# A change to a kernel

A Trainium2 kernel in Tile for eight cores. Each change is traced through the code before it is run; then its result is given, and at the end why.

## The reference

~~~python
import numpy as np
import jax
import jax.numpy as jnp
def _softmax(x, axis=-1):
    return jax.nn.softmax(x, axis=axis)
def _gelu(x):
    return jax.nn.gelu(x, approximate=True)
def _silu(x):
    return jax.nn.silu(x)
def _sigmoid(x):
    return jax.nn.sigmoid(x)
def _layernorm(x, axis=-1, eps=1e-05):
    m = jnp.mean(x, axis=axis, keepdims=True)
    v = jnp.var(x, axis=axis, keepdims=True)
    return (x - m) / jnp.sqrt(v + eps)
def _scatter_add(tgt, idx, src, axis=0):
    return tgt.at[idx].add(src)
def _segment_sum(src, seg, n):
    return jax.ops.segment_sum(src, seg, n)
kernel_name = 'mk_seq_preln_d1_jaxref_r8_322291'
def setup_float32(seed: int=0):
    np.random.seed(seed)
    _w = jnp.asarray
    def _L0_attn_setup():
        import jax, jax.numpy as jnp
        import numpy as np
        D_MODEL = 128
        NUM_HEADS = 16
        D_K = D_MODEL // NUM_HEADS
        MAX_LEN = 128
        BATCH = 8
        SEQ = 128
        key = jax.random.key(0)
        ks = jax.random.split(key, 12)
        s = 0.02
        inp = {'x': jax.random.normal(ks[0], (BATCH, SEQ, D_MODEL), dtype=jnp.float32), 'Wq': jax.random.normal(ks[1], (D_MODEL, D_MODEL), dtype=jnp.float32) * s, 'bq': jnp.zeros((D_MODEL,), dtype=jnp.float32), 'Wk': jax.random.normal(ks[2], (D_MODEL, D_MODEL), dtype=jnp.float32) * s, 'bk': jnp.zeros((D_MODEL,), dtype=jnp.float32), 'Wv': jax.random.normal(ks[3], (D_MODEL, D_MODEL), dtype=jnp.float32) * s, 'bv': jnp.zeros((D_MODEL,), dtype=jnp.float32), 'Wo': jax.random.normal(ks[4], (D_MODEL, D_MODEL), dtype=jnp.float32) * s, 'bo': jnp.zeros((D_MODEL,), dtype=jnp.float32), 'relative_k': jax.random.normal(ks[5], (2 * MAX_LEN - 1, D_K), dtype=jnp.float32), 'relative_v': jax.random.normal(ks[6], (2 * MAX_LEN - 1, D_K), dtype=jnp.float32)}
        return inp
    _L0_attn_in = _L0_attn_setup()
    def _L0_ffn_setup():
        import jax, jax.numpy as jnp
        import numpy as np
        TOP_K = 2
        def gelu(x):
            return jax.nn.gelu(x, approximate=False)
        key = jax.random.key(0)
        ks = jax.random.split(key, 6)
        B, L, D, H, E, S = (4, 256, 128, 256, 8, 2)
        sd = 0.02
        return {'x': jax.random.normal(ks[0], (B, L, D), dtype=jnp.float32), 'router_w': jax.random.normal(ks[1], (D, E), dtype=jnp.float32) * sd, 'router_b': jnp.zeros((E,), dtype=jnp.float32), 'w1': jax.random.normal(ks[2], (E, D, H), dtype=jnp.float32) * sd, 'b1': jnp.zeros((E, H), dtype=jnp.float32), 'w2': jax.random.normal(ks[3], (E, H, D), dtype=jnp.float32) * sd, 'b2': jnp.zeros((E, D), dtype=jnp.float32), 'sw1': jax.random.normal(ks[4], (S, D, H), dtype=jnp.float32) * sd, 'sb1': jnp.zeros((S, H), dtype=jnp.float32), 'sw2': jax.random.normal(ks[5], (S, H, D), dtype=jnp.float32) * sd, 'sb2': jnp.zeros((S, D), dtype=jnp.float32)}
    _L0_ffn_in = _L0_ffn_setup()
    _d = {'L0_attn_x': _L0_attn_in['x'], 'L0_attn_Wq': _L0_attn_in['Wq'], 'L0_attn_bq': _L0_attn_in['bq'], 'L0_attn_Wk': _L0_attn_in['Wk'], 'L0_attn_bk': _L0_attn_in['bk'], 'L0_attn_Wv': _L0_attn_in['Wv'], 'L0_attn_bv': _L0_attn_in['bv'], 'L0_attn_Wo': _L0_attn_in['Wo'], 'L0_attn_bo': _L0_attn_in['bo'], 'L0_attn_relative_k': _L0_attn_in['relative_k'], 'L0_attn_relative_v': _L0_attn_in['relative_v'], 'L0_ffn_router_w': _L0_ffn_in['router_w'], 'L0_ffn_router_b': _L0_ffn_in['router_b'], 'L0_ffn_w1': _L0_ffn_in['w1'], 'L0_ffn_b1': _L0_ffn_in['b1'], 'L0_ffn_w2': _L0_ffn_in['w2'], 'L0_ffn_b2': _L0_ffn_in['b2'], 'L0_ffn_sw1': _L0_ffn_in['sw1'], 'L0_ffn_sb1': _L0_ffn_in['sb1'], 'L0_ffn_sw2': _L0_ffn_in['sw2'], 'L0_ffn_sb2': _L0_ffn_in['sb2']}
    _x0 = _d['L0_attn_x']
    _d['L0_attn_x'] = jax.random.normal(jax.random.fold_in(jax.random.key(0), 1), (16, 512, 128), dtype=_x0.dtype)
    del _x0
    return _d
def reference_float32(L0_attn_x, L0_attn_Wq, L0_attn_bq, L0_attn_Wk, L0_attn_bk, L0_attn_Wv, L0_attn_bv, L0_attn_Wo, L0_attn_bo, L0_attn_relative_k, L0_attn_relative_v, L0_ffn_router_w, L0_ffn_router_b, L0_ffn_w1, L0_ffn_b1, L0_ffn_w2, L0_ffn_b2, L0_ffn_sw1, L0_ffn_sb1, L0_ffn_sw2, L0_ffn_sb2):
    def _L0_attn_ref(x, Wq, bq, Wk, bk, Wv, bv, Wo, bo, relative_k, relative_v):
        import jax, jax.numpy as jnp
        import numpy as np
        D_MODEL = 128
        NUM_HEADS = 16
        D_K = D_MODEL // NUM_HEADS
        MAX_LEN = 128
        BATCH = 8
        SEQ = 128
        B, L, D = x.shape
        H, dk = (NUM_HEADS, D_K)
        Q = (x @ Wq.T + bq).reshape(B, L, H, dk).transpose(0, 2, 1, 3)
        K = (x @ Wk.T + bk).reshape(B, L, H, dk).transpose(0, 2, 1, 3)
        V = (x @ Wv.T + bv).reshape(B, L, H, dk).transpose(0, 2, 1, 3)
        rel_pos = jnp.arange(L)[None, :] - jnp.arange(L)[:, None] + (MAX_LEN - 1)
        rel_k = relative_k[rel_pos]
        rel_v = relative_v[rel_pos]
        scale = 1.0 / np.sqrt(dk).astype(np.float32)
        scores = jnp.einsum('bhld,bhrd->bhlr', Q, K) * scale
        scores = scores + jnp.einsum('bhld,lrd->bhlr', Q, rel_k)
        attn = jax.nn.softmax(scores, axis=-1)
        out = jnp.einsum('bhlr,bhrd->bhld', attn, V)
        out = out + jnp.einsum('bhlr,lrd->bhld', attn, rel_v)
        out = out.transpose(0, 2, 1, 3).reshape(B, L, D)
        return out @ Wo.T + bo
    def _L0_ffn_ref(x, router_w, router_b, w1, b1, w2, b2, sw1, sb1, sw2, sb2):
        import jax, jax.numpy as jnp
        import numpy as np
        TOP_K = 2
        def gelu(x):
            return jax.nn.gelu(x, approximate=False)
        B, L, D = x.shape
        E = router_b.shape[0]
        S = sw1.shape[0]
        xf = x.reshape(-1, D)
        sh = gelu(jnp.einsum('nd,sdh->snh', xf, sw1) + sb1[:, None, :])
        shared_out = (jnp.einsum('snh,shd->nd', sh, sw2) + sb2.sum(0)) / S
        gates = xf @ router_w + router_b
        topv, topi = jax.lax.top_k(gates, TOP_K)
        probs = jax.nn.softmax(topv, axis=-1)
        comb = jnp.einsum('nke,nk->ne', jax.nn.one_hot(topi, E, dtype=xf.dtype), probs)
        h = gelu(jnp.einsum('nd,edh->enh', xf, w1) + b1[:, None, :])
        y = jnp.einsum('enh,ehd->end', h, w2) + b2[:, None, :]
        moe_out = jnp.einsum('ne,end->nd', comb, y)
        return (shared_out + moe_out).reshape(B, L, D)
    x = L0_attn_x
    x = x + _L0_attn_ref(_layernorm(x, axis=-1), L0_attn_Wq, L0_attn_bq, L0_attn_Wk, L0_attn_bk, L0_attn_Wv, L0_attn_bv, L0_attn_Wo, L0_attn_bo, L0_attn_relative_k, L0_attn_relative_v)
    x = x + _L0_ffn_ref(_layernorm(x, axis=-1), L0_ffn_router_w, L0_ffn_router_b, L0_ffn_w1, L0_ffn_b1, L0_ffn_w2, L0_ffn_b2, L0_ffn_sw1, L0_ffn_sb1, L0_ffn_sw2, L0_ffn_sb2)
    return x
_drawn_inputs = setup_float32
def setup_float32(seed=0):
    import zlib
    import numpy as np
    out = dict(_drawn_inputs(seed))
    spreads = {'L0_attn_bq': (0.0, 0.703),
     'L0_attn_bk': (0.0, 0.8),
     'L0_attn_bv': (0.0, 0.358),
     'L0_attn_bo': (0.0, 0.1),
     'L0_ffn_router_b': (0.0, 0.1),
     'L0_ffn_b1': (0.0, 0.688),
     'L0_ffn_b2': (0.0, 0.1),
     'L0_ffn_sb1': (0.0, 0.689),
     'L0_ffn_sb2': (0.0, 0.1)}
    factors = {'L0_attn_Wk': 8.0, 'L0_attn_Wv': 8.0}
    for name, (base, spread) in spreads.items():
        noise = np.random.default_rng([zlib.crc32(name.encode()), seed]).standard_normal(out[name].shape)
        drawn = base * np.exp(spread * noise) if base else spread * noise
        out[name] = jnp.asarray(drawn.astype(out[name].dtype))
    for name, factor in factors.items():
        out[name] = (out[name] * factor).astype(out[name].dtype)
    return out
def setup_inputs():
    return {k: jnp.asarray(v).astype(jnp.bfloat16) for k, v in setup_float32(0).items()}
def reference(**inputs):
    out = reference_float32(**{k: v.astype(jnp.float32) for k, v in inputs.items()})
    return jax.tree.map(lambda v: v.astype(jnp.bfloat16), out)
~~~

## The kernel

This version passes the check below.

~~~python
import math
import concourse.bass as bass
from concourse import mybir
from concourse.masks import make_identity
BF = mybir.dt.bfloat16
F32 = mybir.dt.float32
ACT = mybir.ActivationFunctionType
ALU = mybir.AluOpType
AX = mybir.AxisListType
ENG = mybir.EngineType
OFF = 505
UW = 1024
KW = 890
SCALE = 1.0 / math.sqrt(8.0)
def input_shard_spec():
    return {"L0_attn_x": ("core_a", None, None)}
def lstat(li):
    return 8 * (li // 2) + li % 2
def kernel(tc, ins, outs):
    nc = tc.nc
    PE, DVE, SC, PL, SP = nc.tensor, nc.vector, nc.scalar, nc.gpsimd, nc.sync
    out = outs[0]
    x = ins["L0_attn_x"]
    pid = nc.partition_id()
    q = pid % 4
    from contextlib import ExitStack
    es = ExitStack()
    with es:
        cst = es.enter_context(tc.sbuf_pool(name="cst", bufs=1))
        dram = es.enter_context(tc.tile_pool(name="dram", bufs=1, space=bass.MemoryType.DRAM))
        apool = es.enter_context(tc.sbuf_pool(name="apool", bufs=8))
        fes = ExitStack()
        fr = fes.enter_context(tc.sbuf_pool(name="fr", bufs=1))
        def mm(o, l, r, start, stop=True):
            return PE.matmul(o, l, r, start=start, stop=stop, skip_group_check=True)
        rk, rv = ins["L0_attn_relative_k"], ins["L0_attn_relative_v"]
        xt = fr.tile([128, 4, 8, 128], BF, name="xt")
        xv = x.rearrange("b (c p) d -> c p b d", p=128)
        wnat = fr.tile([128, 4, 128], BF, name="wnat")
        brow = cst.tile([2, 128], BF, name="brow")
        rkn = fr.tile([128, 2, 8], BF, name="rkn")
        def row(n):
            return ins[n].rearrange("(o d) -> o d", o=1)
        for hf in range(2):
            SP.dma_start(out=xt[:, 0, 4 * hf:4 * hf + 4], in_=xv[0, :, 4 * hf:4 * hf + 4])
        SC.dma_start(out=rkn[:, 0, :], in_=rk[0:128, :])
        SC.dma_start(out=rkn[0:127, 1, :], in_=rk[128:255, :])
        SC.dma_start(out=wnat[:, 2, :], in_=ins["L0_attn_Wv"][:, :])
        SP.dma_start(out=wnat[:, 0, :], in_=ins["L0_attn_Wk"][:, :])
        SP.dma_start(out=wnat[:, 1, :], in_=ins["L0_attn_Wq"][:, :])
        SP.dma_start(out=brow[0:1, :], in_=row("L0_attn_bq"))
        SP.dma_start(out=brow[1:2, :], in_=row("L0_attn_bv"))
        for c in range(1, 4):
            SP.dma_start(out=xt[:, c], in_=xv[c])
        SP.dma_start(out=wnat[:, 3, :], in_=ins["L0_attn_Wo"][:, :])
        QL = cst.tile([128, 3, 8, 8, 8, 4], BF, name="QL")
        ones = cst.tile([128, 8], BF, name="ones")
        DVE.memset(ones[:], 1.0)
        warm = cst.tile([128, 8], F32, name="warm")
        SC.activation(warm[:], ones[:], ACT.Exp)
        neghalf = cst.tile([128, 8], F32, name="neghalf")
        DVE.memset(neghalf[:], -0.5)
        euler = cst.tile([128, 8], F32, name="euler")
        DVE.memset(euler[:], math.e)
        ident = cst.tile([128, 128], BF, name="ident")
        make_identity(nc, ident[:])
        for c in range(3):
            DVE.memset(QL[:, c].rearrange("p l k b i -> p (l k b i)"), 0.0)
        wbase = 6 - 2 * q
        early = cst.tile([128, 4], BF, name="early")
        ql0 = QL[:, 0].rearrange("p l k b i -> p (l k b i)")
        DVE.tensor_copy(early[:, 0:1], ql0[:, bass.ds(wbase, 1)])
        DVE.tensor_copy(early[:, 1:2], ql0[:, bass.ds(q, 1)])
        extv = dram.tile([1024, 9], BF, name="extv")
        PL.dma_start(out=extv[0:129, 0:8], in_=rv[0:1, :].broadcast_to([129, 8]))
        PL.dma_start(out=extv[129:384, 0:8], in_=rv[:, :])
        PL.dma_start(out=extv[384:639, 0:8], in_=rv[:, :])
        PL.dma_start(out=extv[639:1024, 0:8], in_=rv[254:255, :].broadcast_to([385, 8]))
        PL.dma_start(out=extv[:, 8:9].rearrange("(p s) o -> p s o", p=128), in_=ones[:].unsqueeze(2))
        wbase = 6 - 2 * q
        maskh = cst.tile([128, 8], F32, name="maskh")
        DVE.tensor_reduce(maskh[:], ident[:].rearrange("p (f k d) -> p k f d", f=2, k=8), AX.XY, ALU.add)
        maskg = cst.tile([128, 4], F32, name="maskg")
        DVE.tensor_reduce(maskg[:], ident[:].rearrange("p (j g d) -> p g j d", j=4, g=4), AX.XY, ALU.add)
        selb = cst.tile([128, 8, 128], BF, name="selb")
        def build_selb():
            idv = ident[:].rearrange("p (f b k) -> p b f k", f=2, b=8)
            for b in range(8):
                PL.tensor_copy(selb[:, b, :].rearrange("p (m d) -> p m d", d=8).rearrange("p (f k) d -> p f k d", f=2),
                               idv[:, b].unsqueeze(3).broadcast_to([128, 2, 8, 8]))
        psS = es.enter_context(tc.psum_pool(name="psS", bufs=3))
        psA = es.enter_context(tc.psum_pool(name="psA", bufs=1))
        def ps2(dt=F32, n=1024):
            return psS.tile([128, n], dt, name="S")
        flip = [0]
        def ps1(dt=F32):
            flip[0] ^= 1
            return psA.tile([128, 512 if dt is F32 else 1024], dt, name="av" if flip[0] else "ar")
        wT = cst.tile([128, 4, 128], BF, name="wT")
        wc = fr.tile([128, 3, 128], BF, name="wc")
        wnm = fr.tile([128, 3], F32, name="wnm")
        wj = fr.tile([128, 128], BF, name="wj")
        bcol = cst.tile([128, 2], F32, name="bcol")
        bvt = cst.tile([128, 128], BF, name="bvt")
        bob2 = cst.tile([128, 128], F32, name="bob2")
        xn = fr.tile([128, 4, 8, 128], BF, name="xn")
        xnT = fr.tile([128, 4, 1024], BF, name="xnT")
        KT = cst.tile([128, 4, 8, 128], BF, name="KT")
        KT2 = cst.tile([128, 2, 8, 128], BF, name="KT2")
        V = cst.tile([128, 4, 8, 128], BF, name="V")
        xnTo = fr.tile([128, 4, 8, 16, 2], BF, name="xnTo")
        Qall = fr.tile([128, 4, 8, 32], BF, name="Qall")
        Qli = fr.tile([128, 3, 8, 8, 4], BF, name="Qli")
        Qd = dram.tile([3, 128, 256], BF, name="Qd")
        Qx = cst.tile([128, 8, 8, 128], BF, name="Qx")
        stt = fr.tile([128, 4, 8, 6], F32, name="stt")
        rstd1 = fr.tile([128, 4, 8], F32, name="rstd1")
        var1 = fr.tile([128, 4, 8], F32, name="var1")
        def center(i):
            SC.activation(wj[:], wnat[:, i, :], ACT.Copy, scale=-1.0 / 128, accum_out=wnm[:, i:i + 1])
            SC.activation(wc[:, i, :], wnat[:, i, :], ACT.Identity, bias=wnm[:, i:i + 1])
        def bn(c, lo, hi):
            for i in range(lo, hi):
                DVE.bn_stats(stt[:, c, i, :], xt[:, c, i, :])
        def variance(pool, st, v, n, shape):
            d = pool.tile([128, *shape], F32, name=n + "d")
            sv = pool.tile([128, *shape], F32, name=n + "s")
            at = [slice(None)] * (1 + len(shape))
            DVE.tensor_tensor(d[:], st[(*at, 1)], st[(*at, 4)], ALU.subtract)
            DVE.scalar_tensor_tensor(sv[:], st[(*at, 2)], 128e-5, st[(*at, 5)], ALU.add, ALU.add)
            DVE.scalar_tensor_tensor(d[:], d[:], 0.25, d[:], ALU.mult, ALU.mult)
            DVE.scalar_tensor_tensor(v, sv[:], 1.0 / 128, d[:], ALU.mult, ALU.add)
        def chunk_var(c, lo=0, hi=8):
            variance(fr, stt[:, c, lo:hi], var1[:, c, lo:hi], f"a{c}{lo}", [hi - lo])
            PL.tensor_tensor(rstd1[:, c, lo:hi], var1[:, c, lo:hi], neghalf[:, lo:hi], ALU.pow)
        def scale_x(eng, c, lo, hi):
            if eng is SC:
                for i in range(lo, hi):
                    SC.activation(xn[:, c, i, :], xt[:, c, i, :], ACT.Copy, scale=rstd1[:, c, i:i + 1])
            else:
                eng.tensor_tensor(xn[:, c, lo:hi, :], xt[:, c, lo:hi, :], rstd1[:, c, lo:hi].unsqueeze(2).broadcast_to([128, hi - lo, 128]), ALU.mult)
        def trans(c, hf, ev):
            p = ps1(BF)
            for i in range(4):
                PE.transpose(p[:, 128 * i:128 * i + 128], xn[:, c, 4 * hf + i, :], ident[:])
            ev(xnT[:, c, 512 * hf:512 * hf + 512], p[:, 0:512])
        def own(c):
            DVE.tensor_copy(xnTo[:, c].unsqueeze(3), xnT[:, c].rearrange("p (b i q e) -> p b i q e", b=8, i=16, q=4)[:, :, :, bass.ds(q, 1), :])
        def qproj(c):
            p = ps1()
            mm(p[:, 0:256], wT[:, 1, :], xnTo[:, c].rearrange("p b i e -> p (b i e)"), True)
            DVE.tensor_scalar(Qall[:, c].rearrange("p b l -> p (b l)"), p[:, 0:256], bcol[:, 0:1], None, ALU.add)
        def kproj(c, hf, ev):
            p = ps1()
            mm(p[:, 0:512], wT[:, 0, :], xnT[:, c, 512 * hf:512 * hf + 512], True)
            ev(KT[:, c, 4 * hf:4 * hf + 4, :].rearrange("p b r -> p (b r)"), p[:, 0:512])
        def kt2(c):
            DVE.tensor_scalar(KT2[:, c - 2].rearrange("p b r -> p (b r)"), KT[:, c].rearrange("p b r -> p (b r)"), bcol[:, 1:2], None, ALU.add)
        def qx(eng, c, lo, hi):
            for k in range(lo, hi):
                if eng is SC:
                    SC.activation(Qx[:, k, :, 32 * c:32 * c + 32], Qall[:, c], ACT.Copy, scale=maskh[:, k:k + 1])
                else:
                    eng.tensor_scalar(Qx[:, k, :, 32 * c:32 * c + 32], Qall[:, c], maskh[:, k:k + 1], None, ALU.mult)
        def rowpos(l):
            return 16 * (l // 2) + 8 * (1 - l % 2)
        def ql(c):
            PL.tensor_copy(Qli[:, c - 1], Qall[:, c].rearrange("p b (i l) -> p l b i", l=8))
            SP.dma_start(out=Qd[c - 1], in_=Qli[:, c - 1].rearrange("p l b i -> p (l b i)"))
            qv = Qd[c - 1].rearrange("(f k d) (l m) -> f l d k m", f=2, k=8, l=8)
            for l in range(8):
                for f in range(2):
                    SP.dma_start(out=QL[64 * f + rowpos(l):64 * f + rowpos(l) + 8, c - 1, l].rearrange("p k b i -> p k (b i)"), in_=qv[f, l])
        def chunk_v(c, hf):
            p = ps1()
            for i in range(4):
                mm(p[:, 128 * i:128 * i + 128], xnT[:, c, 512 * hf + 128 * i:512 * hf + 128 * i + 128], wT[:, 2, :], i == 0)
            DVE.tensor_copy(V[:, c, 4 * hf:4 * hf + 4, :].rearrange("p t d -> p (t d)"), p[:, 0:512])
        RkW = fr.tile([128, 1024], BF, name="RkW")
        RkT = cst.tile([128, 1024], BF, name="RkT")
        RkS = cst.tile([128, 1024], BF, name="RkS")
        extkr = fr.tile([128, 2, 16, 8], BF, name="extkr")
        kd = dram.tile([8, 1024], BF, name="kd")
        DVE.tensor_copy(extkr[:, 0], rkn[:, 0, :].unsqueeze(1).broadcast_to([128, 16, 8]))
        DVE.tensor_copy(extkr[0:127, 1], rkn[0:127, 1, :].unsqueeze(1).broadcast_to([127, 16, 8]))
        cp = DVE.tensor_copy
        prk = ps1(BF)
        PE.transpose(prk[:, 0:128], extkr[:, 0].rearrange("p h d -> p (h d)"), ident[:])
        PE.transpose(prk[:, 128:255], extkr[0:127, 1].rearrange("p h d -> p (h d)"), ident[0:127, 0:127])
        center(0)
        center(1)
        center(2)
        bn(0, 0, 4)
        chunk_var(0, 0, 4)
        bn(0, 4, 8)
        chunk_var(0, 4, 8)
        DVE.tensor_copy(RkW[:, 384:639], prk[:, 0:255])
        PL.tensor_copy(RkW[:, 129:384], RkW[:, 384:639])
        PL.tensor_copy(RkW[:, 0:129], RkW[:, 384:385].broadcast_to([128, 129]))
        PL.tensor_copy(RkW[:, 639:1024], RkW[:, 638:639].broadcast_to([128, 385]))
        PL.tensor_copy(RkT[:, 0:1018], RkW[:, bass.ds(wbase, 1018)])
        pw = ps1(BF)
        for i in range(2):
            PE.transpose(pw[:, 128 * i:128 * i + 128], wc[:, i, :], ident[:])
        PE.transpose(pw[:, 256:258], brow[:], ident[0:2, 0:2])
        scale_x(DVE, 0, 0, 4)
        DVE.tensor_scalar(wT[:, 0, :], pw[:, 0:128], SCALE, None, ALU.mult)
        DVE.tensor_copy(wT[:, 1, :], pw[:, 128:256])
        DVE.tensor_copy(bcol[:, 0:1], pw[:, 256:257])
        DVE.tensor_copy(bvt[:], pw[:, 257:258].broadcast_to([128, 128]))
        scale_x(DVE, 0, 4, 6)
        scale_x(SC, 0, 6, 8)
        trans(0, 0, cp)
        trans(0, 1, SC.copy)
        bn(1, 0, 3)
        DVE.tensor_copy(bcol[:, 1:2], RkW[:, 638:639])
        own(0)
        kproj(0, 0, SC.copy)
        qproj(0)
        qx(DVE, 0, 0, 5)
        qx(SC, 0, 5, 8)
        kproj(0, 1, SC.copy)
        bn(1, 3, 8)
        chunk_var(1)
        SP.dma_start(out=kd[:, :], in_=RkW[0:8, :])
        for lh in range(4):
            ksrc = kd[:, bass.ds(wbase + (24 - 8 * lh), 993)]
            for f in range(2):
                SP.dma_start(out=RkS[64 * f + 16 * lh:64 * f + 16 * lh + 16, 25:1017],
                             in_=bass.AP(ksrc.tensor, ksrc.offset, [[1, 2], [1024, 8], [1, 992]]))
        RV = cst.tile([128, KW, 9], BF, name="RV")
        bob = cst.tile([128, 128], BF, name="bob")
        SP.dma_start(out=bob[:], in_=row("L0_attn_bo").broadcast_to([128, 128]))
        vsrc = extv[bass.ds(wbase, KW + 127), :]
        SP.dma_start(out=RV[:].rearrange("p k d -> p (k d)"), in_=bass.AP(vsrc.tensor, vsrc.offset, [[9, 128], [1, KW * 9]]))
        def late_loads():
            xo = fr.tile([128, 4, 256], BF, name="xo")
            xov = x.rearrange("b (lb i q e) d -> lb b i q (e d)", lb=4, q=4, e=2)
            for lb in range(4):
                SP.dma_start(out=xo[:, lb, :].rearrange("p (o f) -> p o f", o=1), in_=xov[lb][:, :, bass.ds(q, 1), :])
            return xo
        w1 = cst.tile([128, 10, 256], BF, name="w1")
        w2 = cst.tile([128, 10, 2, 128], BF, name="w2")
        rw = cst.tile([128, 8], BF, name="rw")
        rbb = cst.tile([128, 8], BF, name="rbb")
        b1n = cst.tile([20, 128], BF, name="b1n")
        b2n = cst.tile([10, 128], BF, name="b2n")
        SP.dma_start(out=b1n[0:4, :], in_=ins["L0_ffn_sb1"].rearrange("e (c h) -> (e c) h", c=2))
        SP.dma_start(out=b1n[4:20, :], in_=ins["L0_ffn_b1"].rearrange("e (c h) -> (e c) h", c=2))
        SP.dma_start(out=b2n[0:8, :], in_=ins["L0_ffn_b2"][:, :])
        SP.dma_start(out=b2n[8:10, :], in_=ins["L0_ffn_sb2"][:, :])
        def ffn_loads():
            SP.dma_start(out=w1[:, 0:2, :], in_=ins["L0_ffn_sw1"].rearrange("e d h -> d e h"))
            SP.dma_start(out=w2[:, 0:2], in_=ins["L0_ffn_sw2"].rearrange("e (c h) d -> h e c d", c=2))
            SP.dma_start(out=w1[:, 2:10, :], in_=ins["L0_ffn_w1"].rearrange("e d h -> d e h"))
            SP.dma_start(out=w2[:, 2:10], in_=ins["L0_ffn_w2"].rearrange("e (c h) d -> h e c d", c=2))
            SP.dma_start(out=rw[:], in_=ins["L0_ffn_router_w"][:, :])
            SP.dma_start(out=rbb[:], in_=row("L0_ffn_router_b").broadcast_to([128, 8]))
        xres = cst.tile([128, 4, 2, 128], F32, name="xres")
        ocs = [cst.tile([128, 8, 32], F32, name=f"oc{i}") for i in range(2)]
        ocn = cst.tile([128, 4, 2, 8, 16], BF, name="ocn")
        R = cst.tile([128, 128], F32, name="R")
        Rb = cst.tile([128, 128], BF, name="Rb")
        orel = cst.tile([128, 8, 32], BF, name="orel")
        OT = cst.tile([32, 8, 2, 8, 8], BF, name="OT")
        Ats = {}
        AVt = {}
        def pair(lb, c, s):
            if (lb, c) not in Ats:
                At = apool.tile([128, 32, 128], BF, name="At")
                Ats[(lb, c)] = At
            A = Ats[(lb, c)]
            lh, bq = s // 2, s % 2
            skip = 128 * c - (128 * lb + 64 * lh + 63) >= 127
            li0 = 32 * lb + 16 * lh
            S = psS.tile([128, 2, 512], F32, name="S")
            Sv = S[:].rearrange("p f (l b k) -> p f b l k", l=16, b=4)
            for b4 in range(4):
                b = 4 * bq + b4
                for f in range(2):
                    lo = 64 * f
                    kk = (KT2[lo:lo + 64, c - 2, b, :] if skip else KT[lo:lo + 64, c, b, :])
                    mm(Sv[:, f, b4], kk, Qx[lo:lo + 64, :, b, li0:li0 + 16].rearrange("p k l -> p l k"), b4 == 0)
            if not skip and lb == 0:
                for l in range(16):
                    u0 = 128 * c - lstat(li0 + l) + OFF
                    for f in range(2):
                        lo = 64 * f
                        mm(S[:, f, 32 * l:32 * l + 32], RkT[lo:lo + 64, u0:u0 + 128],
                           Qx[lo:lo + 64, :, 4 * bq:4 * bq + 4, li0 + l].rearrange("p k b -> p b k"), False)
            elif not skip:
                for g in range(2):
                    I = li0 // 8 + g
                    u0 = 128 * c - 32 * I + OFF
                    for f in range(2):
                        lo = 64 * f
                        mm(S[:, f, 256 * g:256 * g + 256], RkS[lo:lo + 64, u0:u0 + 128],
                           QL[lo:lo + 64, I // 4 - 1, :, :, 4 * bq:4 * bq + 4, I % 4].rearrange("p l k b -> p l b k"), False)
            SC.activation(A[:, 16 * lh:16 * lh + 16, :].rearrange("p l (f b m) -> p f l b m", f=2, b=2)[:, :, :, bq, :],
                          S[:].rearrange("p f (l m) -> p f l m", l=16), ACT.Exp)
        def av_part(lb, bq, c, alt=False):
            if c == 0:
                AVt[bq] = psS.tile([128, 4, 32, 4], F32, name="S") if alt else psA.tile([128, 4, 32, 4], F32, name="av")
            av = AVt[bq]
            A = Ats[(lb, c)][:].rearrange("p l (f b k) -> p f b l k", f=2, b=8)
            for b4 in range(4):
                b = 4 * bq + b4
                for j in range(4):
                    mm(av[32 * j:32 * j + 32, b4], V[:, c, b, 32 * j:32 * j + 32],
                       A[:, j // 2, b, :, 4 * (j % 2):4 * (j % 2) + 4], b4 == 0 and c == 0)
            if c == 3:
                o = ocs[lb % 2][:, 4 * bq:4 * bq + 4, :]
                DVE.tensor_scalar(o, av[:, :, :, 0], maskg[:, 0:1], None, ALU.mult)
                for g in range(1, 4):
                    DVE.scalar_tensor_tensor(o, av[:, :, :, g], maskg[:, g:g + 1], o, ALU.mult, ALU.add)
        def ar_part(lb, c, h):
            if c == 0 and h == 0:
                AVt["ar"] = psA.tile([128, 32, 9], F32, name="ar")
            ar = AVt["ar"]
            for l in range(16 * h, 16 * h + 16):
                kk = 128 * c - lstat(32 * lb + l) + OFF
                mm(ar[:, l, :], Ats[(lb, c)][:, l, :], RV[:, kk, :], l == 0 and c == 0)
            if c == 3 and h == 1:
                sl = slice(32 * lb, 32 * lb + 32)
                DVE.reciprocal(R[:, sl], ar[:, :, 8])
                DVE.tensor_tensor(orel[:].rearrange("p d l -> p l d"), ar[:, :, 0:8],
                                  R[:, sl].unsqueeze(2).broadcast_to([128, 32, 8]), ALU.mult)
                DVE.tensor_copy(Rb[:, sl], R[:, sl])
        chain = {"n": 0}
        def cps(dt):
            if "S" not in chain:
                return psS.tile([128, 1024 if dt is F32 else 2048], dt, name="S")
            chain["n"] ^= 1
            p = chain["S"][:, chain["n"]]
            return p if dt is F32 else p.bitcast(BF)
        def t1_part(lb, alt=False):
            t1 = (cps(BF)[0:32, 0:1024].rearrange("p (d f b k) -> p d f b k", d=8, f=2, b=8) if alt
                  else psA.tile([32, 8, 2, 8, 8], BF, name="ar"))
            for d in range(8):
                PE.transpose(t1[:, d].rearrange("p f b k -> p (f b k)"), orel[:, d, :], ident[:])
            for f in range(2):
                DVE.tensor_copy(OT[:, :, f].rearrange("p b k d -> p d b k"), t1[:, :, f])
        def t2_part(lb, alt=False):
            sl = slice(32 * lb, 32 * lb + 32)
            oc = ocs[lb % 2]
            t2 = cps(F32) if alt else psA.tile([128, 512], F32, name="ar")
            rel = t2[:, 256:384].bitcast(BF)
            for b in range(8):
                mm(t2[:, 32 * b:32 * b + 32], selb[:, b, :], Rb[:, sl], b == 0)
            for b in range(8):
                PE.transpose(rel[:, 32 * b:32 * b + 32], OT[:, b].rearrange("p f k d -> p (f k d)"), ident[0:32, 0:32])
            DVE.tensor_tensor(oc[:], oc[:], t2[:, 0:256].rearrange("p (b l) -> p b l", b=8), ALU.mult)
            DVE.tensor_tensor(ocn[:, lb].rearrange("p e b i -> p b i e"), oc[:].rearrange("p b (i e) -> p b i e", e=2),
                              rel.rearrange("p (b i e) -> p b i e", b=8, e=2), ALU.add)
        def wv2():
            p = ps1(BF)
            PE.transpose(p[:, 0:128], wc[:, 2, :], ident[:])
            PE.transpose(p[:, 128:256], wnat[:, 3, :], ident[:])
            DVE.tensor_copy(wT[:, 2:4, :].rearrange("p a b -> p (a b)"), p[:, 0:256])
        def out_bias():
            p = ps1()
            mm(p[:, 0:128], bvt[:], wT[:, 3, :], True)
            DVE.tensor_tensor(bob2[:], p[:, 0:128], bob[:], ALU.add)
        hold = {}
        def xo_load():
            hold["xo"] = late_loads()
        def residual():
            PL.tensor_tensor(xres[:], hold["xo"][:].rearrange("p b (e d) -> p b e d", e=2),
                             bob2[:].unsqueeze(1).unsqueeze(1).broadcast_to([128, 4, 2, 128]), ALU.add)
            PL.tensor_scalar(w2[:, 0:2], w2[:, 0:2], 0.5, None, ALU.mult)
        def norm_x(c):
            scale_x(DVE, c, 0, 4)
            scale_x(DVE, c, 4, 8)
        b1T = cst.tile([128, 20], F32, name="b1T")
        def bias1():
            p = ps1(BF)
            PE.transpose(p[:, 0:20], b1n[:], ident[0:20, 0:20])
            DVE.tensor_copy(b1T[:], p[:, 0:20])
        L = {}
        def open_late():
            fes.close()
            lt = es.enter_context(tc.sbuf_pool(name="lt", bufs=1, reuse_waits="tile"))
            L["tpool"] = es.enter_context(tc.sbuf_pool(name="tpool", bufs=3, reuse_waits="tile"))
            L["hpool"] = es.enter_context(tc.sbuf_pool(name="hpool", bufs=7, reuse_waits="tile"))
            for n, sh, dt in (("x1", [4, 2, 128], F32), ("xn2", [8, 128], BF), ("xn2T", [8, 128], BF), ("comb", [8, 8], F32), ("combb", [8, 8], BF),
                              ("st2", [8, 6], F32), ("v2", [8], F32), ("m2", [8], F32), ("g", [8, 8], F32), ("m8", [8, 8], F32), ("sel", [8, 8], F32),
                              ("pr", [2, 8], F32), ("dif", [8], F32), ("vd", [8], F32), ("vs", [8], F32)):
                L[n] = lt.tile([128, *sh], dt, name=n)
            L["cT"] = lt.tile([10, 1024], BF, name="cT")
            PL.memset(L["cT"][:], 0.5)
            L["osb"] = [lt.tile([128, 2, 2, 128], BF, name=f"osb{i}") for i in range(2)]
            L["every"] = [lt.tile([128, 8, 512], BF, name=f"every{i}") for i in range(2)]
        def post1(lb):
            x1, st2, v2, m2, d, sv = L["x1"], L["st2"], L["v2"], L["m2"], L["vd"], L["vs"]
            p = cps(F32)
            for e in range(2):
                mm(p[:, 128 * e:128 * e + 128], ocn[:, lb, e].rearrange("p b i -> p (b i)"), wT[:, 3, :], e == 0)
            DVE.tensor_tensor(x1[:, lb], p[:, 0:256].rearrange("p (e d) -> p e d", e=2), xres[:, lb], ALU.add)
            t = slice(2 * lb, 2 * lb + 2)
            for e in range(2):
                DVE.bn_stats(st2[:, 2 * lb + e, :], x1[:, lb, e, :])
            DVE.tensor_tensor(d[:, t], st2[:, t, 1], st2[:, t, 4], ALU.subtract)
            DVE.scalar_tensor_tensor(sv[:, t], st2[:, t, 2], 128e-5, st2[:, t, 5], ALU.add, ALU.add)
            DVE.scalar_tensor_tensor(d[:, t], d[:, t], 0.25, d[:, t], ALU.mult, ALU.mult)
            DVE.scalar_tensor_tensor(v2[:, t], sv[:, t], 1.0 / 128, d[:, t], ALU.mult, ALU.add)
            PL.tensor_tensor(v2[:, t], v2[:, t], neghalf[:, 0:2], ALU.pow)
            DVE.tensor_tensor(m2[:, t], st2[:, t, 1], st2[:, t, 4], ALU.add)
            DVE.tensor_scalar_mul(m2[:, t], m2[:, t], 0.5)
        def post2d(lb):
            x1, xn2, v2, m2 = L["x1"], L["xn2"], L["v2"], L["m2"]
            for e in range(2):
                i = 2 * lb + e
                DVE.tensor_scalar(xn2[:, i, :], x1[:, lb, e, :], m2[:, i:i + 1], v2[:, i:i + 1], ALU.subtract, ALU.mult)
        def post2t(lb):
            p = cps(BF)
            for e in range(2):
                PE.transpose(p[:, 128 * e:128 * e + 128], L["xn2"][:, 2 * lb + e, :], ident[:])
            DVE.tensor_copy(L["xn2T"][:, 2 * lb:2 * lb + 2, :].rearrange("p t d -> p (t d)"), p[:, 0:256])
        def post3(lb):
            g, m8, dif = L["g"], L["m8"], L["dif"]
            t = slice(2 * lb, 2 * lb + 2)
            p = cps(F32)
            for e in range(2):
                mm(p[:, 8 * e:8 * e + 8], L["xn2T"][:, 2 * lb + e, :], rw[:], e == 0)
            DVE.tensor_tensor(g[:, t], p[:, 0:16].rearrange("p (t e) -> p t e", t=2), rbb[:].unsqueeze(1).broadcast_to([128, 2, 8]), ALU.add)
            for e in range(2):
                DVE.max(m8[:, 2 * lb + e, :], g[:, 2 * lb + e, :])
            DVE.tensor_tensor(dif[:, t], m8[:, t, 1], m8[:, t, 0], ALU.subtract)
            PL.tensor_tensor(dif[:, t], euler[:, 0:2], dif[:, t], ALU.pow)
        def post4d(lb):
            g, m8, dif, pr, sel, comb, combb = L["g"], L["m8"], L["dif"], L["pr"], L["sel"], L["comb"], L["combb"]
            t = slice(2 * lb, 2 * lb + 2)
            bc = [128, 2, 8]
            DVE.tensor_scalar(pr[:, 0, t], dif[:, t], 1.0, None, ALU.add)
            DVE.tensor_tensor(sel[:, t], g[:, t], m8[:, t, 0:1].broadcast_to(bc), ALU.is_ge)
            DVE.reciprocal(pr[:, 0, t], pr[:, 0, t])
            DVE.tensor_tensor(comb[:, t], g[:, t], m8[:, t, 1:2].broadcast_to(bc), ALU.is_ge)
            DVE.tensor_tensor(pr[:, 1, t], pr[:, 0, t], dif[:, t], ALU.mult)
            DVE.tensor_tensor(pr[:, 0, t], pr[:, 0, t], pr[:, 1, t], ALU.subtract)
            DVE.tensor_tensor(comb[:, t], comb[:, t], pr[:, 1, t].unsqueeze(2).broadcast_to(bc), ALU.mult)
            DVE.tensor_tensor(sel[:, t], sel[:, t], pr[:, 0, t].unsqueeze(2).broadcast_to(bc), ALU.mult)
            DVE.tensor_tensor(comb[:, t], comb[:, t], sel[:, t], ALU.add)
            DVE.tensor_copy(combb[:, t], comb[:, t])
        def post4t(lb):
            p = cps(BF)
            for e in range(2):
                PE.transpose(p[0:8, 128 * e:128 * e + 128], L["combb"][:, 2 * lb + e, :], ident[:])
            DVE.tensor_copy(L["cT"][0:8, 256 * lb:256 * lb + 256], p[0:8, 0:256])
        hs = {}
        def ffn_h(hf, e):
            p = psS.tile([128, 2, 512], F32, name="S")
            h = L["hpool"].tile([128, 2, 512], BF, name="h")
            for c in range(2):
                mm(p[:, c, :], w1[:, e, 128 * c:128 * c + 128], L["xn2T"][:, 4 * hf:4 * hf + 4, :].rearrange("p t d -> p (t d)"), True)
            for c in range(2):
                SC.activation(h[:, c, :], p[:, c, :], ACT.Gelu, bias=b1T[:, 2 * e + c:2 * e + c + 1])
            hs[(hf, e)] = h
        ys = {}
        def ffn_y(hf, e):
            h = hs.pop((hf, e))
            x1, comb = L["x1"], L["comb"]
            if e != 1:
                ys[0] = psA.tile([128, 512], F32, name="av" if e % 2 == 0 else "ar")
            y = ys[0]
            for t in range(4):
                for c in range(2):
                    mm(y[:, 128 * t:128 * t + 128], h[:, c, 128 * t:128 * t + 128], w2[:, e, c, :], t == 0 and c == 0 and e != 1)
                if e == 1:
                    tt = 4 * hf + t
                    mm(y[:, 128 * t:128 * t + 128], L["cT"][:, 128 * tt:128 * tt + 128], b2n[:], False)
            a = x1[:, 2 * hf:2 * hf + 2]
            if e == 1:
                DVE.tensor_tensor(a, a, y[:].rearrange("p (b e d) -> p b e d", b=2, e=2), ALU.add)
            elif e in (2, 4, 6):
                tmp = L["tpool"].tile([128, 2, 2, 128], F32, name="tmp")
                DVE.tensor_tensor(tmp[:].rearrange("p b e d -> p (b e) d"), y[:].rearrange("p (t d) -> p t d", t=4),
                                  comb[:, 4 * hf:4 * hf + 4, e - 2:e - 1].broadcast_to([128, 4, 128]), ALU.mult)
                PL.tensor_tensor(a, a, tmp[:], ALU.add)
            elif e > 2:
                for t in range(4):
                    ai = x1[:, 2 * hf + t // 2, t % 2, :]
                    o = ai if e < 9 else L["osb"][hf][:, t // 2, t % 2, :]
                    DVE.scalar_tensor_tensor(o, y[:, 128 * t:128 * t + 128], comb[:, 4 * hf + t, e - 2:e - 1], ai, ALU.mult, ALU.add)
        ov = out.rearrange("(h b) (hf lb i q e) d -> hf h lb b i q (e d)", h=2, hf=2, lb=2, q=4, e=2)
        def gather(hf):
            every, osb = L["every"][hf], L["osb"][hf]
            with tc.collective(replica_groups=[list(range(8))], shared_outs=[every[:]], sems=1) as cc:
                (recv,) = cc.sems
                cc.remote_dma_broadcast_einops(every[:], osb[:].rearrange("p b e d -> p (b e d)"), remote_sem=recv, repeat="R p f -> S p R f")
                cc.wait_inc(recv, 16, acquire=[every[:]])
            for h in range(2):
                for lb in range(2):
                    SP.dma_start(out=ov[hf, h, lb], in_=every[:, 4 * h:4 * h + 4, 256 * lb:256 * lb + 256])
        def av(lb, bq, *cs):
            for c in cs:
                av_part(lb, bq, c)
        def ar(lb, *us):
            for u in us:
                ar_part(lb, u // 2, u % 2)
        def P0(*ns):
            for n in ns:
                pair(0, n // 4, n % 4)
        P0(0)
        norm_x(1)
        trans(1, 0, cp)
        trans(1, 1, cp)
        bn(2, 0, 4)
        P0(1)
        kproj(1, 0, cp)
        kproj(1, 1, cp)
        bn(2, 4, 8)
        chunk_var(2)
        P0(2, 3)
        own(1)
        qproj(1)
        ql(1)
        norm_x(2)
        trans(2, 0, cp)
        trans(2, 1, cp)
        bn(3, 0, 8)
        chunk_var(3)
        P0(4)
        kproj(2, 0, cp)
        kproj(2, 1, cp)
        kt2(2)
        P0(5, 6, 7)
        norm_x(3)
        trans(3, 0, cp)
        trans(3, 1, cp)
        P0(8)
        kproj(3, 0, cp)
        kproj(3, 1, cp)
        kt2(3)
        P0(9, 10)
        own(2)
        qproj(2)
        ql(2)
        own(3)
        P0(11)
        qproj(3)
        ql(3)
        qx(DVE, 1, 0, 8)
        wv2()
        P0(12)
        chunk_v(0, 0)
        P0(13)
        chunk_v(1, 0)
        P0(14, 15)
        build_selb()
        xo_load()
        ffn_loads()
        chunk_v(2, 0)
        chunk_v(3, 0)
        out_bias()
        for c in (2, 3):
            qx(PL, c, 0, 8)
        residual()
        def P(lb, j):
            for n in (2 * j, 2 * j + 1):
                if lb < 3:
                    pair(lb, n // 4, n % 4)
                else:
                    pair(lb, (n % 8) // 2, 2 * (n % 2) + n // 8)
        P(1, 0)
        chunk_v(0, 1)
        chunk_v(1, 1)
        av(0, 0, 0, 1)
        P(1, 1)
        av(0, 0, 2, 3)
        P(1, 2)
        chunk_v(2, 1)
        chunk_v(3, 1)
        bias1()
        ar(0, 0, 1)
        P(1, 3)
        av(0, 1, 0, 1)
        P(1, 4)
        av(0, 1, 2, 3)
        P(1, 5)
        ar(0, 2, 3)
        P(1, 6)
        ar(0, 4, 5)
        P(1, 7)
        ar(0, 6, 7)
        open_late()
        P(2, 0)
        av(1, 0, 0, 1)
        t1_part(0)
        P(2, 1)
        t2_part(0)
        av(1, 0, 2, 3)
        P(2, 2)
        ar(1, 0, 1)
        P(2, 3)
        post1(0)
        av(1, 1, 0, 1)
        post2d(0)
        P(2, 4)
        post2t(0)
        av(1, 1, 2, 3)
        P(2, 5)
        post3(0)
        ar(1, 2, 3)
        P(2, 6)
        post4d(0)
        ar(1, 4, 5)
        P(2, 7)
        post4t(0)
        ar(1, 6, 7)
        P(3, 0)
        av(2, 0, 0, 1)
        t1_part(1)
        P(3, 1)
        t2_part(1)
        av(2, 0, 2, 3)
        P(3, 2)
        ar(2, 0, 1)
        P(3, 3)
        post1(1)
        av(2, 1, 0, 1, 2, 3)
        post2d(1)
        P(3, 4)
        post2t(1)
        ar(2, 2, 3, 4)
        P(3, 5)
        post3(1)
        ar(2, 5, 6, 7)
        av(3, 0, 0, 1)
        P(3, 6)
        post4d(1)
        av(3, 0, 2, 3)
        t1_part(2, alt=True)
        ar(3, 0, 1)
        P(3, 7)
        post4t(1)
        ar(3, 2, 3, 4)
        av(3, 1, 0, 1, 2)
        SC.activation(warm[:], ones[:], ACT.Gelu)
        chain["S"] = psS.tile([128, 2, 512], F32, name="S")
        ffn_h(0, 0)
        ffn_h(0, 1)
        ar(3, 5, 6, 7)
        av(3, 1, 3)
        t2_part(2, alt=True)
        ffn_h(0, 2)
        t1_part(3, alt=True)
        post1(2)
        ffn_h(0, 3)
        ffn_y(0, 0)
        ffn_y(0, 1)
        t2_part(3, alt=True)
        post2d(2)
        ffn_h(0, 4)
        ffn_y(0, 2)
        post1(3)
        ffn_h(0, 5)
        post2t(2)
        ffn_y(0, 3)
        post2d(3)
        ffn_h(0, 6)
        post3(2)
        ffn_y(0, 4)
        ffn_h(0, 7)
        post2t(3)
        ffn_y(0, 5)
        post4d(2)
        ffn_h(0, 8)
        post3(3)
        ffn_y(0, 6)
        ffn_h(0, 9)
        post4t(2)
        ffn_y(0, 7)
        post4d(3)
        ffn_h(1, 0)
        ffn_y(0, 8)
        ffn_h(1, 1)
        post4t(3)
        ffn_y(0, 9)
        gather(0)
        ffn_h(1, 2)
        for e in range(10):
            if e + 3 < 10:
                ffn_h(1, e + 3)
            ffn_y(1, e)
        gather(1)
~~~

## The check

Each version is built for the chip and then run in the instruction-level simulator with its race detector on. The run must end, and the outputs must be finite and agree with the reference within bounds. A version can fail by a data race, a semaphore race, a deadlock, NaN or inf, wrong values, a read of memory that it has not written, or a refusal by the build. The simulator fills memory that was never written with NaN and refuses most reads of bytes that still belong to an earlier tile. Tile gives a tile its slot at its first write; tiles of one tag take their slots in the order in which the code first writes them, while other ready work may be reordered; a deadlock over slots is found when the kernel is built.

## Change 1, to the kernel above

~~~diff
--- before.py
+++ after.py
@@ -471,12 +471,12 @@
             a = x1[:, 2 * hf:2 * hf + 2]
             if e == 1:
                 DVE.tensor_tensor(a, a, y[:].rearrange("p (b e d) -> p b e d", b=2, e=2), ALU.add)
-            elif e in (2, 4, 6):
+            elif e in ():
                 tmp = L["tpool"].tile([128, 2, 2, 128], F32, name="tmp")
                 DVE.tensor_tensor(tmp[:].rearrange("p b e d -> p (b e) d"), y[:].rearrange("p (t d) -> p t d", t=4),
                                   comb[:, 4 * hf:4 * hf + 4, e - 2:e - 1].broadcast_to([128, 4, 128]), ALU.mult)
                 PL.tensor_tensor(a, a, tmp[:], ALU.add)
-            elif e > 2:
+            elif e > 1:
                 for t in range(4):
                     ai = x1[:, 2 * hf + t // 2, t % 2, :]
                     o = ai if e < 9 else L["osb"][hf][:, t // 2, t % 2, :]
@@ -587,52 +587,53 @@
         av(1, 0, 0, 1)
         t1_part(0)
         P(2, 1)
-        t2_part(0)
         av(1, 0, 2, 3)
         P(2, 2)
+        t2_part(0)
+        av(1, 1, 0, 1)
+        P(2, 3)
+        av(1, 1, 2, 3)
+        P(2, 4)
         ar(1, 0, 1)
-        P(2, 3)
         post1(0)
-        av(1, 1, 0, 1)
+        P(2, 5)
+        ar(1, 2, 3)
         post2d(0)
-        P(2, 4)
+        P(2, 6)
         post2t(0)
-        av(1, 1, 2, 3)
-        P(2, 5)
-        post3(0)
-        ar(1, 2, 3)
-        P(2, 6)
-        post4d(0)
         ar(1, 4, 5)
         P(2, 7)
-        post4t(0)
+        post3(0)
         ar(1, 6, 7)
         P(3, 0)
         av(2, 0, 0, 1)
         t1_part(1)
+        post4d(0)
         P(3, 1)
         t2_part(1)
         av(2, 0, 2, 3)
         P(3, 2)
-        ar(2, 0, 1)
+        post4t(0)
+        av(2, 1, 0, 1)
+        ar(2, 0)
         P(3, 3)
         post1(1)
-        av(2, 1, 0, 1, 2, 3)
+        av(2, 1, 2, 3)
+        ar(2, 1, 2)
+        P(3, 4)
+        ar(2, 3, 4, 5)
         post2d(1)
-        P(3, 4)
+        P(3, 5)
         post2t(1)
-        ar(2, 2, 3, 4)
-        P(3, 5)
+        av(3, 0, 0, 1)
+        ar(2, 6, 7)
+        P(3, 6)
         post3(1)
-        ar(2, 5, 6, 7)
-        av(3, 0, 0, 1)
-        P(3, 6)
-        post4d(1)
         av(3, 0, 2, 3)
-        t1_part(2, alt=True)
         ar(3, 0, 1)
         P(3, 7)
-        post4t(1)
+        t1_part(2, alt=True)
+        post4d(1)
         ar(3, 2, 3, 4)
         av(3, 1, 0, 1, 2)
         SC.activation(warm[:], ones[:], ACT.Gelu)
@@ -644,6 +645,7 @@
         t2_part(2, alt=True)
         ffn_h(0, 2)
         t1_part(3, alt=True)
+        post4t(1)
         post1(2)
         ffn_h(0, 3)
         ffn_y(0, 0)
~~~

### Trace

1. Hunks, in order.
 - `elif e in ():` turns off the branch that allocates `tmp` from `tpool` and runs `PL.tensor_tensor(a, a, tmp[:], ALU.add)`.
 - `elif e > 1:` sends experts 2, 4 and 6 to the per-token DVE form: PSUM tags `av`/`ar`, `comb`, `x1`.
 - The lb=2 section is reordered: `t2_part(0)`, `av(1,..)`, `ar(1,..)` and `post1`..`post3(0)` move. Touched: tags `av`, `ar`, `S`, and `OT`, `ocs`, `ocn`.
 - The lb=3 section is reordered: `post4d(0)`, `post4t(0)`, `av(2,..)`, `ar(2,..)`, `av(3, 0, 0, 1)`, `t1_part(2)`, `post2d(1)`, `post2t(1)`, `post3(1)` and `post4d(1)` move.
 - `post4t(1)` moves past `chain["S"]`, so it takes a chain half instead of its own `S` tile.

2. Does the expert hunk keep the sum? For hf=0, e=2, t=0: `ai = x1[:, 0, 0, :]`, `o = ai`, scalar `comb[:, 0, 0:1]`, input `y[:, 0:128]`. For t=3: `x1[:, 1, 1, :]`, `comb[:, 3, 0:1]`. For hf=1, e=6, t=1: `x1[:, 2, 1, :]`, `comb[:, 5, 4:5]`. The removed branch added `y * comb[..., e-2]` into the same x1 rows, so the products and the targets match. e=0 falls through every arm, e=1 takes the first, and e=9 still writes `osb`.

3. Are the operands legal? One tensor input is PSUM fp32, the other is SBUF fp32, and the scalar is a [128,1] SBUF slice. The Trainium skill's PSUM page allows VectorE at most one tensor input from PSUM, with pointer scalars not counted; `y` is the only one. Output and input coincide exactly, element for element. No GpSimd access to x1 remains in this loop, and the e=9 writer of `osb` reads x1 after earlier DVE writes, which are tracked accesses.

4. `tpool` is now entered with no tile. Nothing reads `L["tpool"]` outside the dead branch, so no unwritten bytes follow. The three slots of 128 partitions × 2 KiB disappear, so space shrinks by 6 KiB per partition. How the builder treats a pool without tiles is not printed; no refusal can be derived.

5. Tag `ar`, one slot. First-write order is `t1_part(0)`, `t2_part(0)`, ar(1), `t1_part(1)`, `t2_part(1)`, ar(2), ar(3), then the odd `ys` from e=3. Is any opened inside another's life? ar(1) runs u=0,1 after P(2,4), 2,3 after P(2,5), 4,5 after P(2,6) and 6,7 after P(2,7); nothing between takes `ar`, since `post1(0)`, `post2t(0)` and `post3(0)` use `cps`, tag `S`. ar(2) runs 0 | 1,2 | 3,4,5 | 6,7, all eight units once each. Its interleaved calls are `post1(1)`, `post2d(1)`, `post2t(1)` and av calls, none on `ar`. ar(3) opens after `ar(2, 6, 7)`; its units are 0,1 | 2,3,4 | 5,6,7, and `t1_part(2, alt=True)` uses `cps`. No cycle over this slot.

6. Tag `av`: av(1,0) is c=0,1 then 2,3; av(1,1) is the same; av(2,0), av(2,1), av(3,0) and av(3,1) follow. Each `c == 0` opens after the previous `c == 3` has been read into `ocs`. The four c values occur in order every time, so `b4 == 0 and c == 0` starts each group once. Different tags sit in different tiles, and accumulation groups do not share a bank here.

7. `At` has eight slots. P(3,0) to P(3,3) first write (3,0)..(3,3), because c=(n%8)//2 gives c=j there; these follow (1,0)..(1,3). The last readers of lb=1 are `av(1, 1, 2, 3)`, after P(2,3), and `ar(1, 6, 7)`, after P(2,7). Both stand before P(3,0), so a slot release never waits on later code.

8. Are moved reads of `At` too early? `av(1, 1, 0, 1)` reads lb=1, complete before P(2,0). For lb=3, j=0..3 has bq=0 and j=4..7 has bq=1 with c=j-4. `av(3, 0, 0, 1)` after P(3,5) reads b 0..3, finished by P(3,1); `av(3, 0, 2, 3)` needs P(3,3). `ar(3, 0, 1)` needs c=0 in both halves, finished at P(3,4), and runs after P(3,6). `ar(3, 2, 3, 4)` and `av(3, 1, 0, 1, 2)` come after P(3,7). All covered.

9. The single buffers. `orel`: written at ar(0,7), read by `t1_part(0)` after P(2,0), rewritten at ar(1,7); read by `t1_part(1)` after P(3,0), rewritten at ar(2,7) after P(3,5); read by `t1_part(2)` after P(3,7), rewritten at ar(3,7) later. Moving `t1_part(2)` past `ar(3, 0, 1)` is harmless, since only c=3, h=1 writes it. `OT`: `t2_part(0)` reads before `t1_part(1)` writes; `t2_part(1)` before `t1_part(2)`; `t2_part(2)` before `t1_part(3)`.

10. `ocs[0]` is finished by av(0,1), read by `t2_part(0)` after P(2,2), and next written by `av(2, 0, 2, 3)` after P(3,1). `ocs[1]` is finished by `av(1, 1, 2, 3)`, read by `t2_part(1)` after P(3,1), and next written by `av(3, 0, 2, 3)` after P(3,6). The delayed t2 therefore does not meet a newer block.

11. The post chain. lb=0: t2, `post1` (P(2,4)), `post2d` (P(2,5)), `post2t`, `post3`, `post4d` (P(3,0)), `post4t` (P(3,2)). lb=1: t2 (P(3,1)), `post1` (P(3,3)), `post2d`, `post2t`, `post3` (P(3,6)), `post4d` (P(3,7)). Every producer precedes its consumer. `ffn_h(0, 0)` needs `xn2T` rows 0..3; `post2t(1)` after P(3,5) writes the last of them.

12. The late `post4t(1)`: does any read of cT precede it? Only e=1 reads it, through `L["cT"][:, 128 * tt:128 * tt + 128]`; for hf=0 that is columns 0..511. `post4t(1)` writes rows 0..7 of columns 256..511 and stands before `ffn_h(0, 3)`, `ffn_y(0, 0)` and `ffn_y(0, 1)`. Rows 8 and 9 hold the memset 0.5. `comb` for tokens 2,3 is written by `post4d(1)`, well before `ffn_y(0, 2)`.

13. Chain halves shift parity: `t2_part(2)` 1, `t1_part(3)` 0, `post4t(1)` 1, `post1(2)` 0, `t2_part(3)` 1, `post1(3)` 0, `post2t(2)` 1, `post3(2)` 0, `post2t(3)` 1, `post3(3)` 0, `post4t(2)` 1, `post4t(3)` 0. Each half is 512 fp32 = 2 KiB, one bank; the bf16 view has 1024 columns and `post4t` needs 256. Each user evacuates inside its own function before the half comes round again, and those accesses are to one tile, so Tile orders them. Could stale written-bits leak? `post1(2)` starts with `e == 0`, which clears its bank, as the skill's PSUM page states for `first_mm`; transposes overwrite.

14. Tag `S`: `t1_part(2)` takes a slot before `chain["S"]` and frees it after its two copies, which need only `orel`. The chain tile is first written in `t2_part(2)`, after `ffn_h(0, 0)` and `ffn_h(0, 1)`; afterwards two slots serve `ffn_h`, each freed by its own Gelu reads. `post4t(1)` asks for no slot now. No wait on later code arises.

15. Weighing: every moved read has its writer ahead, and every single-slot tag stays nested. The riskiest new access is the cT read in `ffn_y(0, 1)`, closed by `post4t(1)` standing before `post1(2)`. The residual doubt is the empty `tpool`, for which no printed line shows a fault. The forecast is a pass.

Verdict before the run: it passes the check (chance of passing: 91 in 100).

### Result

The version passed the check.

## Why change 1 passed

A near version gave wrong values:

~~~text
AssertionError: relative error 3.671390e-02 > 2e-2
assert 0.03671390418618049 < 0.02
~~~

From that version to this one:

~~~diff
--- before.py
+++ after.py
@@ -477,5 +477,5 @@
                                   comb[:, 4 * hf:4 * hf + 4, e - 2:e - 1].broadcast_to([128, 4, 128]), ALU.mult)
                 PL.tensor_tensor(a, a, tmp[:], ALU.add)
-            elif e > 2:
+            elif e > 1:
                 for t in range(4):
                     ai = x1[:, 2 * hf + t // 2, t % 2, :]
~~~

The easiest place to break was the first hunk. `elif e in ():` switches off the arm that handled experts 2, 4 and 6, so each must be caught by a later arm.

`elif e > 1:` catches all three. It multiplies each 128-column block of `y` by `comb[:, 4 * hf + t, e - 2:e - 1]` and adds it to the same `x1` rows as the removed code.

The near version differs in that line alone and has `elif e > 2:`. Experts 4 and 6 still passed that test, but e=2 matched no arm. Its matmuls filled `y`, and no instruction added the result to `x1`; the next expert opened another PSUM tile. Since `e - 2` is 0, the matmul product of routed expert 0 was missing for every token that chose it, in both halves.

Nothing was unordered or unwritten, so the only sign was the numeric one: `relative error 3.671390e-02 > 2e-2`. The rule comes from the code: each routed e from 2 to 9 must reach exactly one accumulating arm. In the kernel before the change, `elif e in (2, 4, 6):` took e=2, so `e > 2` was enough there.

On a chip. No chip run of this version is shown, and a pass in the simulator leaves that open.

The trace in hindsight. Step 2 decided it: it follows e=2 and e=6 into the new arm and matches rows and weights.

Step 6 is false in "accumulation groups do not share a bank here". `av` is 4 x 32 x 4 = 512 fp32, one bank, and its four `b4` column blocks share it in each quadrant. They are sound because `b4 == 0 and c == 0` starts only the first and the columns are disjoint.

Step 4 left the handling of an empty `tpool` open; the pass settles that it builds. Step 15 named the cT read as riskiest, while the near version broke at the expert arm.

To carry over. When a change empties one arm of an if/elif chain that accumulates terms, run every index through the remaining conditions and check that each term is added exactly once, the boundary index first.
